# A change to a kernel

A Trainium2 kernel in raw Bass. Each change is traced through the code before it is run; then its result is given, and at the end why.

## The inputs

The reference program's inputs, by name, type and shape:

~~~text
x: float32 [8, 128, 128]
ctx_768: float32 [8, 128, 96]
L0_attn_W_in: float32 [128, 684]
L0_attn_W_out: float32 [256, 128]
L0_attn_dt_bias: float32 [4]
L0_attn_D_param: float32 [4]
L0_attn_Bn_g: float32 [64]
L0_attn_Bn_b: float32 [64]
L0_attn_Cn_g: float32 [64]
L0_attn_Cn_b: float32 [64]
L0_xattn_w_q: float32 [128, 1024]
L0_xattn_w_kv: float32 [96, 2048]
L0_xattn_w_out: float32 [1024, 128]
L0_xattn_b_out: float32 [128]
L0_ffn_w1: float32 [8, 512, 128]
L0_ffn_w2: float32 [8, 128, 256]
L0_ffn_router_w: float32 [8, 128]
L1_attn_W_qkv: float32 [384, 128]
L1_attn_b_qkv: float32 [384]
L1_attn_W_out: float32 [128, 128]
L1_attn_b_out: float32 [128]
L1_xattn_Wq: float32 [128, 1024]
L1_xattn_Wk: float32 [96, 1024]
L1_xattn_Wv: float32 [96, 1024]
L1_xattn_Wo: float32 [1024, 128]
L1_xattn_bo: float32 [128]
L1_xattn_q_down: float32 [128, 32]
L1_xattn_q_up: float32 [32, 1024]
L1_xattn_q_alpha: float32 [1]
L1_xattn_k_down: float32 [96, 32]
L1_xattn_k_up: float32 [32, 1024]
L1_xattn_k_alpha: float32 [1]
L1_xattn_v_down: float32 [96, 32]
L1_xattn_v_up: float32 [32, 1024]
L1_xattn_v_alpha: float32 [1]
L1_xattn_o_down: float32 [1024, 32]
L1_xattn_o_up: float32 [32, 128]
L1_xattn_o_alpha: float32 [1]
L1_xattn_Wk_ipa: float32 [96, 1024]
L1_xattn_Wv_ipa: float32 [96, 1024]
L1_ffn_w_router: float32 [128, 8]
L1_ffn_w_gating: float32 [128, 8]
L1_ffn_w_gate: float32 [8, 128, 512]
L1_ffn_w_up: float32 [8, 128, 512]
L1_ffn_w_down: float32 [8, 512, 128]
~~~

## The kernel

This version passes the check below. Parts that the changes do not touch are left out, as marked.

~~~python
from contextlib import ExitStack
import numpy as np
import concourse.bass as bass
from concourse import mybir
F32 = mybir.dt.float32
BF16 = mybir.dt.bfloat16
F32R = mybir.dt.float32r
ALU = mybir.AluOpType
ACT = mybir.ActivationFunctionType
AX = mybir.AxisListType.X
P = 128
NB = 8
D = 128
# ... lines 14 to 22 left out
NE = 8
# ... lines 24 to 37 left out
    def wait(self, n=None):
# ... lines 39 to 50 left out
        self.bank = [ctx.enter_context(nc.psum_tensor(f"bank{n}", [P, 512], F32)) for n in range(8)]
        self.x = sb("x", [P, NB + 1, D])
        self.ctx_t = sb("ctx_t", [DC, NB + 1, P])
        self.ident = sb("ident", [P, P])
# ... lines 55 to 182 left out
    upper, strict, after = (sb(n, [P, P]) for n in ("upper", "strict", "after"))
# ... lines 184 to 189 left out
        self.pg = pg
# ... lines 191 to 272 left out
        self.pg, self.KS = pg, P - IPA if layer else P
# ... lines 274 to 298 left out
        both = bc(self.m[:, :].unsqueeze(1), [P, 2, NH])
# ... lines 300 to 302 left out
class MixSteps:
    NI = NB * IPA
    def __init__(self, pg, ctx, start, last_banks):
        self.pg, self.w, self.start = pg, pg.cross_w[1], start
# ... lines 307 to 319 left out
        self.before = {u: uses[i - 2] for i, u in enumerate(uses) if i >= 2 and u not in self.own_bank}
# ... lines 321 to 336 left out
    def tensor_product(self, pe, c, h):
# ... lines 338 to 340 left out
        ps = self.bank(u)
# ... lines 342 to 345 left out
        else:
            mm = nc.tensor.matmul(ps[:, :], self.down_t[:, 1 + h, :], low["up_o"][:, :, :].rearrange("p i d -> p (i d)"),
# ... lines 348 to 358 left out
    def tensor_wq_t(self, pe, h):
# ... lines 360 to 362 left out
        for t in range(4):
            mm = self.pg.nc.tensor.transpose(self.bank(u)[:, t * P:(t + 1) * P], self.w["q"][:, (4 * h + t) * P:(4 * h + t + 1) * P],
                                             self.pg.ident[:, :])
        mm.then_inc(self.ready, 1)
    def tensor_keys(self, pe, n, h):
        pg, u = self.pg, f"K{n}{h}"
# ... lines 369 to 374 left out
    def tensor_x(self, pe):
        self.free_bank(pe, "x")
        pe.wait_ge(self.xn_ready, 2)
        for n in range(2):
            mm = self.pg.nc.tensor.transpose(self.bank("x")[:, n * P:(n + 1) * P], self.start.xn[n][:, :], self.pg.ident[:, :])
# ... lines 380 to 506 left out
        V, (st, mv, ve, _) = self.pg.nc.vector, self.start.norm
# ... lines 508 to 561 left out
def state_space_project(pg, fold0, zx, br, logd, past, now, upper, strict, after):
# ... lines 563 to 565 left out
    with ExitStack() as ctx:
        (var_ready, rstd_ready, xn_ready, xt_ready, xt_copied, zx_ready, small_ready, zx_copied,
         small_copied, bc_var_ready, bc_rstd_ready, masks0, masks_done, order_sem, sp_in, sp_exp, sp_one, sp_ln, sg_done,
         phase_in, phase_ready, trig_in, trig_done, adt_ready, dec_done, shift_in, shifted, silu_done, sel_done) = pg.sems("sp", (
            "var_ready rstd_ready xn_ready xt_ready xt_copied zx_ready small_ready zx_copied "
            "small_copied bc_var_ready bc_rstd_ready masks_zeroed masks_done order softplus_in softplus_exp softplus_one "
            "softplus_ln sigmoid_done phase_in phase_ready trig_in trig_done adt_ready decay_done shift_in shifted silu_done sel_done"))
        sb = lambda n, s: pg.sbuf("sp_" + n, s, ctx=ctx)
        w_in, gb, dtb, dpar = (pg.ssm[n] for n in ("w_in", "gb", "dtb", "dpar"))
# ... lines 575 to 606 left out
        def _(sp):
            pg.wait_loads(sp, "w_in")
# ... lines 609 to 636 left out
        def _(pe):
            for b in range(NB):
                pe.wait_ge(xn_ready, b + 1)
                nc.tensor.transpose(pg.bank[b // 4][:, (b % 4) * P:(b % 4 + 1) * P], xn[:, b, :],
                                    pg.ident[:, :]).then_inc(xt_ready, 1)
            fold0.tensor_transposes(pe)
            pg.wait_loads(pe, "w_in")
            for b in range(NB):
                pe.wait_ge(xt_copied, b // 4 + 1)
                if b >= 2:
                    pe.wait_ge(zx_copied, b - 1)
                nc.tensor.matmul(pg.bank[2 + b % 2][:, :], xt[:, b, :], w_in[:, 0:2 * DI],
# ... lines 649 to 654 left out
                nc.tensor.matmul(pg.bank[4 + b % 2][:, 0:NBC], xt[:, b, :], w_in[:, 2 * DI:],
# ... lines 656 to 676 left out
        def _(act):
            for h in range(2):
                fold0.scalar_context(act, h)
            for h in range(2):
                act.wait_ge(xt_ready, 4 * h + 4)
                nc.scalar.copy(xt[:, 4 * h:4 * h + 4, :].rearrange("p b l -> p (b l)"),
                               pg.bank[h][:, :]).then_inc(xt_copied, 1)
# ... lines 684 to 705 left out
            nc.scalar.activation(zx[:, :, 0:DI], zx[:, :, 0:DI], ACT.Silu).then_inc(silu_done, 1)
# ... lines 707 to 798 left out
def state_space_mix(pg, start, zx, br, logd, past, now, upper, strict, after):
    nc = pg.nc
    w_out = pg.ssm["w_out"]
    with ExitStack() as ctx:
        steps = MixSteps(pg, ctx, start, (pg.bank[2], pg.bank[3], pg.bank[0]))
        (rl_first, rl_in, bct_ready, bct_copied, cb_ready, lg_ready, cbm_done, e_done, g_done, xs_done, own_done, y_ready,
         summed, y_done, yt_ready, yt_copied, o_ready, x_done) = pg.sems("sm", (
            "first_triangles rl_in bct_ready bct_copied cb_ready decay_sum_ready cb_masked decay_done mix_ready xs_done own_done y_ready "
# ... lines 807 to 812 left out
        bc_ps, lg_ps, y_ps = pg.bank[0:2], pg.bank[2:4], pg.bank[4:6]
        out_ps = y_ps
# ... lines 815 to 832 left out
        def _(pe):
            def transpose_bc(n, p):
                for k in range(2):
                    nc.tensor.transpose(bc_ps[p][0:NS, k * P:(k + 1) * P], br[:, n, k, :], pg.ident[:, :]).then_inc(bct_ready, 1)
# ... lines 837 to 852 left out
            def turn(j, p, ahead, nxt):
# ... lines 854 to 857 left out
                for h in range(SH):
                    mm = nc.tensor.matmul(y_ps[p][:, h * NS:(h + 1) * NS], g[p][:, h, :], xs[p][:, h, :],
                                          start=True, stop=True)
                mm.then_inc(y_ready, 1)
# ... lines 862 to 866 left out
                for t in range(2):
                    mm = nc.tensor.transpose(y_ps[p][:, DI + t * P:DI + (t + 1) * P], y[p][:, t * P:(t + 1) * P],
                                             pg.ident[:, :])
# ... lines 870 to 882 left out
        def _(act):
# ... lines 884 to 894 left out
            def turn(j, p, ahead, nxt):
# ... lines 896 to 899 left out
                nc.scalar.copy(yt[p][:, :, :].rearrange("p t l -> p (t l)"), y_ps[p][:, DI:2 * DI]).then_inc(yt_copied, 1)
# ... lines 901 to 907 left out
        def _(dve):
# ... lines 909 to 925 left out
            def turn(j, p, ahead, nxt):
                t = t1[p][:, :, :].rearrange("p h n -> p (h n)")
                dve.wait_ge(y_ready, j + 1)
                dve.wait_ge(own_done, j + 1)
                V.tensor_tensor(t, y_ps[p][:, 0:DI], t, ALU.add).then_inc(summed, 1)
# ... lines 931 to 987 left out
def cross_attention(pg, layer, side, ffn, start):
# ... lines 989 to 992 left out
    with ExitStack() as ctx:
# ... lines 994 to 1058 left out
        before = {u: max([count[v] for v in uses[:i] if bank_of(v) == bank_of(u)], default=0) for i, u in enumerate(uses)}
# ... lines 1060 to 1138 left out
        def _(pe):
# ... lines 1140 to 1142 left out
            def x_transpose(n):
                if n < NB:
                    free_bank(("x", n, 0))
                    pe.wait_ge(xn_ready, n + 1 - DONE)
                    mm = nc.tensor.transpose(proj[0][:, 0:P], xn[n % 2][:, :], pg.ident[:, :])
# ... lines 1148 to 1260 left out
            def image_transpose(n):
                free_bank(("p", n, 0))
                pe.wait_ge(p2_ready, n + 1)
                nc.tensor.transpose(proj[0][0:NH * IPA, 0:P], s2[n % 2][:, :, :].rearrange("p h k -> p (h k)"),
                                    pg.ident[:, :]).then_inc(proj_ready, 1)
# ... lines 1266 to 1558 left out
class ImageProducts:
    def __init__(self, pg, ctx):
        self.pg, self.w = pg, pg.cross_w[1]
# ... lines 1562 to 1564 left out
        self.ps = self.vt_ps = pg.bank[6]
    def tensor_keys(self, pe):
        for t in range(NT):
            mm = self.pg.nc.tensor.matmul(self.ps[:, t * 64:(t + 1) * 64], self.w["wq_t"][:, t, :],
                                          self.w["img2"][1][:, t, :, :].rearrange("p g n -> p (g n)"), start=True, stop=True)
        mm.then_inc(self.qk_ready, 1)
    def tensor_values(self, pe):
        pe.wait_ge(self.qk_copied, 1)
        for t in range(NT):
            mm = self.pg.nc.tensor.matmul(self.ps[:, t * 64:(t + 1) * 64], self.w["o"][:, t, :],
                                          self.w["img2"][0][:, t, :, :].rearrange("p g n -> p (g n)"), start=True, stop=True)
        mm.then_inc(self.vw_ready, 1)
    def tensor_transposes(self, pe, half):
# ... lines 1578 to 1580 left out
        for b in range(4 * half, 4 * half + 4):
            mm = self.pg.nc.tensor.transpose(self.vt_ps[0:NH * IPA, (b % 4) * P:(b % 4 + 1) * P],
                                             self.vwb[:, b, :, :].rearrange("p h k -> p (h k)"), self.pg.ident[:, :])
        mm.then_inc(self.vt_ready, 1)
    def scalar_keys(self, act):
        act.wait_ge(self.qk_ready, 1)
        self.pg.nc.scalar.mul(self.w["qk_image"][:, :, :].rearrange("p b (h k) -> p b h k", k=IPA),
                              self.ps[:, :].rearrange("p (h b k) -> p b h k", h=NH, b=NB), HD ** -0.5).then_inc(self.qk_copied, 1)
    def scalar_values(self, act):
        act.wait_ge(self.vw_ready, 1)
        self.pg.nc.scalar.copy(self.vwb[:, :, :, :], self.ps[:, :].rearrange("p (h b k) -> p b h k", h=NH, b=NB)).then_inc(self.vw_copied, 1)
# ... lines 1592 to 1595 left out
class FoldSteps:
    KS = P - IPA
    def __init__(self, pg, start, first_banks, last_banks):
        self.pg, self.start, self.banks, self.last_banks, self.w = pg, start, first_banks, last_banks, pg.cross_w[1]
# ... lines 1600 to 1613 left out
        self.before = {(u, b): ([v for v, c in last[:i] if c == b] or [None])[-1] for i, (u, b) in enumerate(last)}
# ... lines 1615 to 1642 left out
    def tensor_values_t(self, pe, k, weights_copied):
# ... lines 1644 to 1647 left out
        for t in range(4 * k, 4 * k + 4):
            mm = self.pg.nc.tensor.transpose(self.bank(f"wv_t{k}")[:, (t % 4) * P:(t % 4) * P + DC], self.w["v"][:, t * P:(t + 1) * P],
                                             self.pg.ident[0:DC, 0:DC])
# ... lines 1651 to 1670 left out
    def tensor_x(self, pe, maxima_read, count):
        pe.wait_ge(maxima_read, count)
        pe.wait_ge(self.xn_ready, 2)
        for n in range(2):
            mm = self.pg.nc.tensor.transpose(self.bank("x")[:, n * P:(n + 1) * P], self.start.xn[n][:, :], self.pg.ident[:, :])
# ... lines 1676 to 1737 left out
        V, (st, mv, ve, _) = self.pg.nc.vector, self.start.norm
# ... lines 1739 to 1762 left out
def self_attention(pg, start):
# ... lines 1764 to 1769 left out
    with ExitStack() as ctx:
        (wt_ready, zeroed, wt_copied, bias_scaled, var_ready, rstd_ready, norm_order, xn_ready, xt_ready, xt_copied,
         q_ready, k_ready, v_ready, q_copied, k_copied, v_added, s_ready, s_read, nm_ready, nmt_ready, nmt_copied,
         st_ready, bias_added, exp_done, av_ready, av_copied, avt_ready, rinv_done, o_done, ot_ready, ot_copied,
         out_ready, bo_added, x_done) = pg.sems("sa", (
            "wt_ready zeroed wt_copied bias_scaled var_ready rstd_ready norm_order xn_ready xt_ready xt_copied "
# ... lines 1776 to 1791 left out
        xt_ps, nmt_ps = q_ps[:, 0:P], q_ps[:, P:P + P // 2].bitcast(BF16)[:, 0:P]
# ... lines 1793 to 1803 left out
        def _(pool):
# ... lines 1805 to 1811 left out
            def gather(n):
                for k in range(2):
                    nc.gpsimd.indirect_dma_start(gathered[:, n, k, :], None, pg.moe_y,
                                                 bass.IndirectOffsetOnAxis(ap=pg.moe_index[:, n, k:k + 1], axis=0)).then_inc(pg.moe_gathered[n], 16)
            for k in range(SparseFeedForward.OUT):
                pool.wait_ge(pg.moe_y_out[k], 16 * len(range(k, SparseFeedForward.TILES, SparseFeedForward.OUT)))
# ... lines 1818 to 1835 left out
        def _(pe):
            def x_transpose(n):
# ... lines 1838 to 1842 left out
                nc.tensor.transpose(xt_ps, xn[n % 2][:, :], pg.ident[:, :]).then_inc(xt_ready, 1)
            def project_q(n):
                pe.wait_ge(xt_copied, n + 1)
# ... lines 1846 to 1880 left out
            def max_transpose(n):
                pe.wait_ge(nm_ready, 2 * n + 2)
                pe.wait_ge(xt_copied, min(n + 3, NB))
# ... lines 1884 to 1921 left out
            def values_transpose(j):
                pe.wait_ge(av_copied, j + 1)
                pe.wait_ge(k_copied, min(j + 3, NB))
                for c in range(NCH):
                    mm = nc.tensor.transpose(avt[:, c * P:(c + 1) * P], av_sb[:, c * P:(c + 1) * P], pg.ident[:, :])
                mm.then_inc(avt_ready, 1)
            def out_transpose(j):
                pe.wait_ge(o_done, j + 1)
                pe.wait_ge(v_added, min(j + 4, NB))
                nc.tensor.transpose(ot_ps, on[:, :], pg.ident[:, :]).then_inc(ot_ready, 1)
# ... lines 1932 to 1937 left out
            for k in range(4):
                nc.tensor.transpose(score_t[0][:, k * P:(k + 1) * P], w_nat[:, k, :], pg.ident[:, :]).then_inc(wt_ready, 1)
            steps.tensor_values_t(pe, 0, wt_copied)
            image.tensor_keys(pe)
            steps.tensor_values_t(pe, 1, wt_copied)
# ... lines 1943 to 1947 left out
            pe.wait_ge(wt_copied, 3)
# ... lines 1949 to 2012 left out
        def _(act):
            def copy_xt(n):
                act.wait_ge(xt_ready, n + 1)
                if n >= 2:
                    act.wait_ge(v_ready, n - 1)
                nc.scalar.copy(xt[n % 2][:, :], xt_ps).then_inc(xt_copied, 1)
# ... lines 2019 to 2037 left out
            nc.scalar.mul(wqk[:, 0, :, 0:W], heads(0), SCALE).then_inc(wt_copied, 1)
            nc.scalar.copy(wqk[:, 1, :, 0:W], heads(1)).then_inc(wt_copied, 1)
            nc.scalar.copy(wvo[:, :, :].rearrange("p t d -> p (t d)"), score_t[0][:, 2 * P:4 * P]).then_inc(wt_copied, 1)
# ... lines 2041 to 2089 left out
        def _(dve):
# ... lines 2091 to 2105 left out
            def norm_apply(n):
                dve.wait_ge(rstd_ready, n + 1)
                if n >= 2:
                    dve.wait_ge(xt_ready, n - 1)
# ... lines 2110 to 2211 left out
class FeedForward:
    EARLY = NB - 2
    def __init__(self, pg, layer, ctx, side):
        self.pg, self.layer = pg, layer
# ... lines 2216 to 2219 left out
        (self.router_in, self.norm_order, self.var_ready, self.rstd_ready, self.xn_ready, self.xt_ready, self.xt_copied,
         self.low_ready, self.router_t_ready, self.router_t_copied, self.lg_ready, self.lg_read, self.sub_done, self.e_done,
         self.ones_done, self.lower_done, self.order_sem) = pg.sems(f"rt{layer}", (
            "weights_in norm_order var_ready rstd_ready xn_ready xt_ready xt_copied low_ready weights_transposed weights_copied "
            "logits_ready logits_read shifted exp_done ones_done lower_done order"))
        (self.w_in_even, self.w_in_odd, self.wt_ready, self.down_copied, self.w_high, self.w_low, self.gu_ready, self.act_done,
         self.h_done, self.y_ready, self.x_done) = pg.sems(f"ex{layer}", (
            "even_weights_in odd_weights_in weights_transposed down_copied weights_high weights_low gate_up_ready "
            "act_done h_done y_ready x_done"))
# ... lines 2229 to 2240 left out
    def sync_load(self, sp, e):
        a, p = self.pg.a, e % 2
        w_in = (self.w_in_even, self.w_in_odd)[p]
        if self.layer:
            sp.dma_start(self.gate_up[p][:, 0, :], a["L1_ffn_w_gate"][e]).then_inc(w_in, 16)
            sp.dma_start(self.gate_up[p][:, 1, :], a["L1_ffn_w_up"][e]).then_inc(w_in, 16)
            sp.dma_start(self.down[p][:, :, :], a["L1_ffn_w_down"][e].rearrange("(t p) d -> p t d", p=P)).then_inc(w_in, 16)
        else:
            sp.dma_start(self.w1[p][:, :, :], a["L0_ffn_w1"][e].rearrange("(t p) d -> p t d", p=P)).then_inc(w_in, 16)
            sp.dma_start(self.w2[p][:, :], a["L0_ffn_w2"][e]).then_inc(w_in, 16)
# ... lines 2251 to 2263 left out
        V = self.pg.nc.vector
# ... lines 2265 to 2272 left out
    def vector_apply(self, dve, b):
        dve.wait_ge(self.rstd_ready, b + 1)
        if b >= 2:
            dve.wait_ge(self.xt_copied, b - 1)
        self.pg.nc.vector.tensor_scalar(self.xn[b % 2][:, :], self.pg.x[:, b, :], self.mv[:, b, 0:1], self.rs[:, b:b + 1],
                                        ALU.subtract, ALU.mult).then_inc(self.xn_ready, 1)
    def tensor_transpose(self, pe, b, dst, ready):
        pe.wait_ge(self.xn_ready, b + 1)
        self.pg.nc.tensor.transpose(dst, self.xn[b % 2][:, :], self.pg.ident[:, :]).then_inc(ready, 1)
    def scalar_copy(self, act, b, src, ready, count, read):
        act.wait_ge(ready, count)
        self.pg.nc.scalar.copy(self.xt[:, b, :], src).then_inc(self.xt_copied, 1)
        self.pg.nc.scalar.copy(self.xs[0][:, b * P:(b + 1) * P], src).then_inc(read, 1)
    def gpsimd_low(self, pool, b, read, count):
        pool.wait_ge(self.xt_copied, b + 1)
# ... lines 2288 to 2290 left out
    def tensor_early_weights(self, pe, k, bank, ready):
        if k == 0:
            self.wait_weights(pe, 0)
            for t in range(2 * self.FT):
                mm = self.pg.nc.tensor.transpose(bank[:, t * P:(t + 1) * P], self.w1[0][:, t, :], self.pg.ident[:, :])
        else:
            for t in range(self.FT):
                mm = self.pg.nc.tensor.transpose(bank[:, t * P:(t + 1) * P], self.w2[0][:, t * P:(t + 1) * P], self.pg.ident[:, :])
# ... lines 2299 to 2318 left out
    def late_buffers(self, ctx, side, o, qk, vo):
# ... lines 2320 to 2331 left out
        bank = self.pg.bank
        self.y_ps, self.gate_ps, self.up_ps, self.wt_ps = bank[0:2], bank[2:2 + BK], bank[2 + BK:2 + 2 * BK], bank[6:8]
        self.lg_ps, self.router_ps = self.y_ps[1][:, 128:128 + NB * K * NE], self.y_ps[0][:, 128:128 + NE]
        self.xt_ps = [self.y_ps[b - self.EARLY][:, 0:P] for b in range(self.EARLY, NB)]
# ... lines 2336 to 2345 left out
    def sync(self, sp, early_ready, early_count):
        for e in range(2, NE):
            if self.layer:
                sp.wait_ge(self.y_ready, 2 * e - 2)
# ... lines 2350 to 2354 left out
    def gpsimd(self, pool):
# ... lines 2356 to 2363 left out
        if self.layer:
            for e in range(1, NE):
                if e >= 2:
                    pool.wait_ge(self.y_ready, 2 * e - 2)
# ... lines 2368 to 2371 left out
    def tensor(self, pe, last_sum):
        pg, layer, nc, K, FT, EARLY, BK = self.pg, self.layer, self.pg.nc, self.K, self.FT, self.EARLY, self.BK
        PER, TB, F = 2 * FT, HALF // P, FT * P
        xt, xs, w_router, down, high, low, h = self.xt, self.xs, self.w_router, self.down, self.high, self.low, self.h
        y_ps, gate_ps, up_ps, wt_ps, lg_ps, xt_ps = self.y_ps, self.gate_ps, self.up_ps, self.wt_ps, self.lg_ps, self.xt_ps
        wt_ready, w_low, gu_ready, h_done, y_ready, x_done = (self.wt_ready, self.w_low, self.gu_ready, self.h_done, self.y_ready,
                                                              self.x_done)
        down_copied, lg_read, lg_ready, late_copied, xt_copied, low_ready = (
            self.down_copied, self.lg_read, self.lg_ready, self.late_copied, self.xt_copied, self.low_ready)
        def transpose_weights(e):
# ... lines 2382 to 2386 left out
            for t in range(2 * FT):
                mm = nc.tensor.transpose(wt_ps[0][:, t * P:(t + 1) * P], self.w1[p][:, t, :], pg.ident[:, :])
            mm.then_inc(wt_ready, 1)
            for t in range(FT):
                mm = nc.tensor.transpose(wt_ps[1][:, t * P:(t + 1) * P], self.w2[p][:, t * P:(t + 1) * P], pg.ident[:, :])
            mm.then_inc(wt_ready, 1)
        def hidden(e, n, t):
            p, k = e % 2, PER * e + n * FT + t
            if k >= BK:
                pe.wait_ge(h_done, k - BK + 1)
            cols = slice(n * HALF, (n + 1) * HALF)
            for g, ps in enumerate((gate_ps, up_ps)):
                for q, (wp, xp) in enumerate(((low, 0), (high, 1), (high, 0))):
                    mm = nc.tensor.matmul(ps[k % BK][:, :], wp[p][:, g, t * P:(t + 1) * P], xs[xp][:, cols],
                                          start=(q == 0), stop=(q == 2))
            mm.then_inc(gu_ready, 1)
        def output(e, n):
            p = e % 2
            pe.wait_ge(h_done, PER * e + (n + 1) * FT)
            if e:
                pe.wait_ge(x_done, 2 * e - 1 + n)
            elif n:
                pe.wait_ge(lg_read, K)
            for b in range(TB):
                for t in range(FT):
                    mm = nc.tensor.matmul(y_ps[n][:, b * D:(b + 1) * D], h[n][:, t, b * P:(b + 1) * P],
                                          down[p][:, t, :], start=(t == 0), stop=(t == FT - 1))
            mm.then_inc(y_ready, 1)
# ... lines 2415 to 2419 left out
        for t in range(FT):
# ... lines 2421 to 2423 left out
            if t == 0:
                pe.wait_ge(last_sum, 7)
                self.tensor_transpose(pe, NB - 2, xt_ps[0], self.xt_ready)
        if not layer:
            transpose_weights(1)
        self.tensor_transpose(pe, NB - 1, xt_ps[1], self.xt_ready)
        if not layer:
            pe.wait_ge(late_copied, 1)
            nc.tensor.transpose(self.router_ps, self.w_nat[:, :], pg.ident[0:NE, 0:NE]).then_inc(self.router_t_ready, 1)
# ... lines 2433 to 2440 left out
        for n in range(2):
            output(0, n)
        for e in range(1, NE):
# ... lines 2444 to 2454 left out
            for n in range(2):
                output(e, n)
    def scalar(self, act):
        pg, layer, nc, K, FT, EARLY, BK = self.pg, self.layer, self.pg.nc, self.K, self.FT, self.EARLY, self.BK
        PER, TB, F = 2 * FT, HALF // P, FT * P
        s, high, down, lg = self.s, self.high, self.down, self.lg
        gate_ps, wt_ps, xt_ps = self.gate_ps, self.wt_ps, self.xt_ps
        wt_ready, down_copied, w_high, gu_ready, act_done, h_done, y_ready = (
            self.wt_ready, self.down_copied, self.w_high, self.gu_ready, self.act_done, self.h_done, self.y_ready)
        late_copied, sub_done, e_done = self.late_copied, self.sub_done, self.e_done
        def weights_high(e):
            p = e % 2
            if layer:
                self.wait_weights(act, e)
                if e >= 2:
                    act.wait_ge(y_ready, 2 * e - 2)
                nc.scalar.copy(high[p][:, :, :], self.gate_up[p][:, :, :]).then_inc(w_high, 1)
            else:
                act.wait_ge(wt_ready, 2 * e - 1)
                if e >= 2:
                    act.wait_ge(y_ready, 2 * e - 2)
# ... lines 2476 to 2478 left out
        def silu(e, k):
            i = PER * e + k
            act.wait_ge(gu_ready, i + 1)
            if i >= BK:
                act.wait_ge(h_done, i - BK + 1)
            nc.scalar.activation(s[i % BK][:, :], gate_ps[i % BK][:, :], ACT.Silu).then_inc(act_done, 1)
        def copy_late(b):
            self.scalar_copy(act, b, xt_ps[b - EARLY], self.xt_ready, b - EARLY + 1, late_copied)
# ... lines 2487 to 2507 left out
    def vector(self, dve):
        pg, layer, nc, K, FT, EARLY, BK = self.pg, self.layer, self.pg.nc, self.K, self.FT, self.EARLY, self.BK
# ... lines 2510 to 2512 left out
        y_ps, up_ps, lg_ps = self.y_ps, self.up_ps, self.lg_ps
        lg_ready, lg_read, sub_done, e_done, act_done, h_done, y_ready, x_done = (
            self.lg_ready, self.lg_read, self.sub_done, self.e_done, self.act_done, self.h_done, self.y_ready, self.x_done)
        order_sem = self.order_sem
        o, V = Order(dve, order_sem), nc.vector
# ... lines 2518 to 2550 left out
        def product(e, k):
            i = PER * e + k
            dve.wait_ge(act_done, i + 1)
            if e and k % FT == 0:
                dve.wait_ge(y_ready, 2 * e - 1 + k // FT)
            V.tensor_tensor(h[k // FT][:, k % FT, :], s[i % BK][:, :], up_ps[i % BK][:, :], ALU.mult).then_inc(h_done, 1)
        def add(e, n):
            dve.wait_ge(y_ready, 2 * e + n + 1)
            if e:
                dve.wait_ge(x_done, 2 * e + n - 1)
            for b in range(TB):
                ins = V.scalar_tensor_tensor(pg.x[:, n * TB + b, :], y_ps[n][:, b * D:(b + 1) * D],
# ... lines 2563 to 2566 left out
        for e in range(NE):
            for k in range(PER):
                if e == 0 and not layer and k == FT:
                    self.weights_low(dve, V, 1)
                product(e, k)
# ... lines 2572 to 2574 left out
                router_shift()
                router_weights()
                if not layer:
                    keep_two_largest()
            for n in range(2):
                add(e, n)
# ... lines 2581 to 2587 stand in the diff
        (self.router_in, self.weights_in, self.norm_order, self.var_ready, self.rstd_ready, self.xn_ready, self.consts, self.consts_done,
         self.zeroed, self.zero_in, self.order_sem, self.mask_ready, self.before_done, self.index_ready) = pg.sems("rt0", (
            "weights_in expert_weights_in norm_order var_ready rstd_ready xn_ready constants constants_done zeroed zeros_in order "
            "mask_ready before_done index_ready"))
        (self.wt_ready, self.wt_copied, self.late_xt, self.late_copied, self.late_lg, self.late_lg_copied, self.counts_ready,
# ... lines 2593 to 2601 stand in the diff
        some = lambda k, n, s, dt=F32: [sb(f"{n}{p}", s, dt) for p in range(k)]
        self.st, self.mv, self.ve, self.rs = sb("st", [P, NB, 6]), sb("mv", [P, NB, 2]), sb("ve", [P, NB]), sb("rs", [P, NB])
        self.xn, self.xt = some(4, "xn", [P, D]), some(2, "xt", [P, P])
        self.w_router = sb("w_router", [P, NE])
        self.wt = sb("wt", [P, NE * self.WEIGHT])
        self.lg, self.spare = sb("lg", [P, NB, NE]), sb("spare", [P, 1])
        self.chosen, self.mask, self.before = sb("chosen", [P, NB, 2, NE]), sb("mask", [P, NB, NE], BF16), sb("before", [P, NB, NE], BF16)
# ... lines 2609 to 2613 left out
        self.upto = sb("upto", [1, NE, NE])
        self.tile_no = sb("tile_no", [1, self.TILES])
        self.filled, self.tiles, self.ends = sb("filled", [1, NE, NE]), sb("tiles", [1, NE]), sb("ends", [1, NE])
        self.past, self.past_tiles = sb("past", [1, self.TILES, NE]), sb("past_tiles", [1, self.TILES, NE])
        self.expert, self.skipped = sb("expert", [1, self.TILES]), sb("skipped", [1, self.TILES])
# ... lines 2619 to 2627 stand in the diff
        self.w2 = natural[:, NE * 4 * D:NE * 6 * D].rearrange("p (e i) -> p e i", e=NE)
        self.exps, self.sums = qk[0][:, 0, 0:NB * NE].rearrange("p (b e) -> p b e", b=NB), qk[0][:, 1, 0:NB]
# ... lines 2630 to 2636 stand in the diff
            sp.dma_start(self.w_router[:, :], a["L0_ffn_router_w"].rearrange("e d -> d e")).then_inc(self.router_in, 16)
        sp.wait_ge(self.zeroed, 1)
        for table in (pg.moe_x, pg.moe_y):
            rows = table.rearrange("(p k r) d -> p k (r d)", p=P, k=8)
            for k in range(8):
                sp.dma_start(rows[:, k, :], self.wt[:, 0:self.BLOCKS * D // 8]).then_inc(self.zero_in, 16)
    def sync(self, sp, av_ready, count):
        a, pg = self.pg.a, self.pg
# ... lines 2645 to 2649 left out
        row = self.table_values(self.row_table, mybir.EngineType.SP, (self.BLOCKS - 1) * P)
        for k in range(4):
            sp.wait_ge(self.scattered[k], 64)
        for i in range(self.IN):
            self.load_tile(sp, i, row[i])
        for i in range(self.TILES):
            if i + self.IN < self.TILES:
                sp.wait_ge(self.xt_ready, i + 1)
                self.load_tile(sp, i + self.IN, row[i + self.IN])
            sp.wait_ge(self.y_copied, i + 1)
            sp.dma_start(pg.moe_y[bass.ds(row[i], P), :], self.y[i % self.OUT]).then_inc(pg.moe_y_out[i % self.OUT], 16)
    def table_values(self, table, engine, top):
        _, values = self.pg.nc.values_load_multi_w_load_instructions(
            table[0:1, 0:self.TILES], engines=[engine], min_val=0, max_val=top,
            skip_runtime_bounds_check_because="VectorE clamps every entry of the table")
        return values
    def load_tile(self, sp, i, row):
        sp.dma_start(self.x_in[i % self.IN], self.pg.moe_x[bass.ds(row, P), :]).then_inc(self.tile_in[i % self.IN], 16)
    def vector_stats(self, dve, b):
        V = self.pg.nc.vector
# ... lines 2670 to 2683 left out
    def tensor_transpose(self, pe, b, dst, ready):
        pe.wait_ge(self.xn_ready, b + 1)
        self.pg.nc.tensor.transpose(dst, self.xn[b % 4][:, :], self.pg.ident[:, :]).then_inc(ready, 1)
# ... lines 2687 to 2695 left out
        V = self.pg.nc.vector
# ... lines 2697 to 2701 left out
        V = self.pg.nc.vector
# ... lines 2703 to 2710 left out
        V = self.pg.nc.vector
# ... lines 2712 to 2715 left out
        with self.pg.nc.allow_low_precision(reason="whole numbers below 2 ** 24, one of eight is not zero"):
# ... lines 2717 to 2723 left out
    def gpsimd_constants(self, pool):
        g = self.pg.nc.gpsimd
        g.memset(self.wt[:, 0:self.BLOCKS * D // 8], 0.0).then_inc(self.zeroed, 1)
# ... lines 2727 to 2735 left out
        g.iota(self.tile_no[:, :], pattern=[[1, self.TILES]], base=0, channel_multiplier=0, **iota).then_inc(self.consts_done, 1)
# ... lines 2737 to 2751 left out
    def gpsimd_scatter(self, pool, b, places=(0, 1)):
        g, pg = self.pg.nc.gpsimd, self.pg
# ... lines 2754 to 2757 left out
        for k in places:
            g.indirect_dma_start(pg.moe_x, bass.IndirectOffsetOnAxis(ap=pg.moe_index[:, b, k:k + 1], axis=0), self.xn[b % 4][:, :],
# ... lines 2760 to 2769 left out
    def tensor_weights(self, pe, k, exp_done):
# ... lines 2771 to 2773 left out
        if k >= 2:
            pe.wait_ge(self.wt_copied, k - 1)
        for t in range(4):
            src = self.w1[:, k, t, :] if k < NE else self.w2[:, 2 * (k - NE) + t // 2, (t % 2) * P:(t % 2 + 1) * P]
            mm = self.pg.nc.tensor.transpose(self.w_ps[k % 2][:, t * P:(t + 1) * P], src, self.pg.ident[:, :])
        mm.then_inc(self.wt_ready, 1)
    def tensor(self, pe, exp_done):
        pg, nc = self.pg, self.pg.nc
        b6, b7 = NB - 2, NB - 1
        weights = lambda k: self.tensor_weights(pe, k, exp_done)
        position = lambda ps: ps[:, 0:NE]
# ... lines 2785 to 2806 left out
        offset = self.table_values(self.weight_table, mybir.EngineType.PE, (NE - 1) * self.WEIGHT)
        def x_transpose(i):
            pe.wait_ge(self.tile_in[i % self.IN], 16 * (i // self.IN + 1))
            if i >= 2:
                pe.wait_ge(self.xt_copied, i - 1)
# ... lines 2812 to 2847 stand in the diff
        def weights(k):
            act.wait_ge(self.wt_ready, k + 1)
            ps = self.w_ps[k % 2]
            if k < NE:
                ins = nc.scalar.copy(self.wt[:, k * self.WEIGHT:k * self.WEIGHT + 4 * P], ps[:, :])
            else:
                wt = self.wt[:, :].rearrange("p (e w) -> p e w", e=NE)
                ins = nc.scalar.copy(wt[:, 2 * (k - NE):2 * (k - NE) + 2, 4 * P:], ps[:, :].rearrange("p (e i) -> p e i", e=2))
            ins.then_inc(self.wt_copied, 1)
# ... lines 2857 to 2861 left out
        self.scalar_copy(act, NB - 1, self.late_x_ps[:, 0:P], self.late_xt, 2, self.late_copied)
        for k in range(9, 12):
            weights(k)
        act.wait_ge(self.sub_done, 1)
        nc.scalar.activation(self.exps, self.exps, ACT.Exp).then_inc(self.e_done, 1)
        nc.scalar.activation(self.spare[:, :], self.pg.zero[:, :], ACT.Silu).then_inc(self.preloaded, 1)
# ... lines 2868 to 2886 stand in the diff
            eng.wait_ge(self.pg.moe_y_out[i % self.OUT], 16 * (i // self.OUT))
        copy(self.y[i % self.OUT], self.y_ps[i % 2][:, 0:D]).then_inc(self.y_copied, 1)
    def vector(self, dve):
        pg, V = self.pg, self.pg.nc.vector
        b6, b7 = NB - 2, NB - 1
# ... lines 2892 to 2909 left out
        n = self.TILES
# ... lines 2911 to 2918 left out
        o.after(V.tensor_reduce(self.expert[:, :], self.past[:, :, :], AX, ALU.add))
        V.tensor_scalar(self.weight_table[:, 0:n], self.expert[:, :], NE - 1.0, float(self.WEIGHT), ALU.min, ALU.mult).then_inc(self.table_ready, 1)
        o.mark(V.tensor_reduce(self.skipped[:, :], self.past_tiles[:, :, :], AX, ALU.add))
        o.after(V.scalar_tensor_tensor(self.expert[:, :], self.expert[:, :], float(NE), self.tile_no[:, :], ALU.mult, ALU.add))
        o.after(V.tensor_tensor(self.expert[:, :], self.expert[:, :], self.skipped[:, :], ALU.subtract))
# ... lines 2924 to 2944 stand in the diff
                o.after(V.tensor_tensor(self.shares, self.chosen[:, :, :, :], bc(self.exps.unsqueeze(2), [P, NB, 2, NE]), ALU.mult))
                o.mark(V.reciprocal(self.sums, self.sums))
                o.after(V.tensor_reduce(pg.moe_weight[:, :, :], self.shares, AX, ALU.add))
                V.tensor_tensor(pg.moe_weight[:, :, :], pg.moe_weight[:, :, :], bc(self.sums.unsqueeze(2), [P, NB, 2]),
                                ALU.mult).then_inc(pg.moe_weighted, 1)
class TransposedFeedForward(FeedForward):
# ... lines 2951 to 2958 left out
    def late_buffers(self, ctx, side, o, qk, vo):
# ... lines 2960 to 2971 left out
        flat = [t[:, :, :].rearrange("p h d -> p (h d)") for t in vo]
        self.cw_all = [flat[0][:, 1024 * k:1024 * (k + 1)] for k in range(2)]
        self.acc, self.cw_t = flat[1][:, 0:1024], flat[1][0:NE, 1024:2048]
        bank = self.pg.bank
        self.y_ps, self.gate_ps, self.up_ps, misc = bank[0:2], bank[2:4], bank[4:7], bank[7]
        self.xt_ps, self.lg_ps, self.cwt_ps = [misc[:, 0:P], misc[:, P:2 * P]], misc[:, 2 * P:3 * P], misc[0:NE, :]
# ... lines 2978 to 3045 left out
        nc, V = self.pg.nc, self.pg.nc.gpsimd
# ... lines 3047 to 3063 left out
    def tensor(self, pe, last_sum):
        pg, nc, K = self.pg, self.pg.nc, self.K
        FT, PER, N, LAG, TB = self.FT, self.PER, self.N, self.LAG, HALF // P
        xs, (dh, dl) = self.xs, self.down_parts
        def hidden(i):
# ... lines 3069 to 3072 left out
            for g, ps in enumerate((self.gate_ps[i % 2], self.up_ps[i % 3])):
                if g == 0 and i >= 2:
                    pe.wait_ge(self.act_done, i - 1)
                if g == 1 and i >= 3:
                    pe.wait_ge(self.h_done, i - 2)
                for q, (wp, xp) in enumerate(((self.low, 0), (self.high, 1), (self.high, 0))):
                    mm = nc.tensor.matmul(ps[:, :], wp[p][:, g, t * P:(t + 1) * P], xs[xp][:, cols], start=(q == 0), stop=(q == 2))
            mm.then_inc(self.gu_ready, 1)
        def output(i):
            e, n, t = self.split(i)
            p = e % 2
            if i % PER == 0:
                pe.wait_ge(self.d_low, e + 1)
            if e and t == 0:
                pe.wait_ge(self.scaled, 2 * e - 1 + n)
            pe.wait_ge(self.split_done, i + 1)
            for q, (wp, hp) in enumerate(((dl, self.h_high), (dh, self.h_low), (dh, self.h_high))):
                mm = nc.tensor.matmul(self.y_ps[n][:, :], wp[p][:, t, :], hp[i % 4], start=(t == 0 and q == 0), stop=(t == FT - 1 and q == 2))
            mm.then_inc(self.out_done, 1)
# ... lines 3092 to 3097 left out
        def transpose_weights(n):
# ... lines 3099 to 3102 left out
            for b in range(TB):
                mm = nc.tensor.transpose(self.cwt_ps[:, b * P:(b + 1) * P], self.cw[:, n * TB + b, :], pg.ident[:, :])
            mm.then_inc(self.cwt_ready, 1)
        def turn_back(m, part):
            b0, n = self.turns[m]
            for b in range(n):
                cols = slice((b0 + b) % TB * P, ((b0 + b) % TB + 1) * P)
                src = self.tmp[b0 // TB][:, cols] if part else self.acc[:, (b0 + b) * P:(b0 + b + 1) * P]
                mm = nc.tensor.matmul(self.turned_ps[m][:, b * P:(b + 1) * P], src, pg.ident[:, :], start=(part == 0 and b == 0),
# ... lines 3112 to 3117 left out
        self.tensor_transpose(pe, NB - 2, self.xt_ps[0], self.xt_ready)
        hidden(2)
        pe.wait_ge(self.late_copied, 1)
        self.tensor_transpose(pe, NB - 1, self.xt_ps[1], self.xt_ready)
        hidden(3)
        logits()
        output(0)
        pe.wait_ge(self.low_ready, NB)
        for i in range(4, N):
            hidden(i)
            output(i - LAG)
            if i in (6, 7):
                transpose_weights(i - 6)
        output(N - 3)
# ... lines 3132 to 3135 left out
        for i in range(N - 2, N):
            output(i)
# ... lines 3138 to 3143 left out
    def scalar(self, act):
        nc, N, PER = self.pg.nc, self.N, self.PER
        s, lg = self.s, self.lg
        def silu(i):
# ... lines 3148 to 3150 left out
            nc.scalar.activation(s[i % 4], self.gate_ps[i % 2][:, :], ACT.Silu).then_inc(self.act_done, 1)
        def high(i):
            act.wait_ge(self.h_done, i + 1)
# ... lines 3154 to 3156 left out
        def copy_late(b):
            self.scalar_copy(act, b, self.xt_ps[b - self.EARLY], self.xt_ready, b - self.EARLY + 1, self.late_copied)
# ... lines 3159 to 3184 left out
    def vector(self, dve):
        pg, V, K, N, FT, PER = self.pg, self.pg.nc.vector, self.K, self.N, self.FT, self.PER
        s, lg, mx, sm, pr, total = self.s, self.lg, self.mx, self.sm, self.pr, self.total
        o = Order(dve, self.order_sem)
        def product(i):
            dve.wait_ge(self.act_done, i + 1)
            V.tensor_tensor(s[i % 4], s[i % 4], self.up_ps[i % 3][:, :], ALU.mult).then_inc(self.h_done, 1)
# ... lines 3192 to 3194 left out
        def scale(e, n):
# ... lines 3196 to 3200 left out
            V.tensor_tensor(self.tmp[n] if e else self.acc[:, cols], self.y_ps[n][:, :], self.cw_all[e % 2][:, cols],
                            ALU.mult).then_inc(self.scaled, 1)
        def scale_last():
# ... lines 3204 to 3206 left out
            for m in range(2):
                cols = slice(HALF // 2 * m, HALF // 2 * (m + 1))
                V.tensor_tensor(self.tmp[1][:, cols], self.y_ps[1][:, cols], self.cw_all[(NE - 1) % 2][:, HALF:][:, cols],
# ... lines 3210 to 3236 left out
        product(0)
        self.vector_apply(dve, NB - 1)
        for i in range(1, N):
            if i == N - 1:
                scale(NE - 1, 0)
            product(i)
# ... lines 3243 to 3256 left out
def routed_rows(pg, ctx):
    blocks, sparse = SparseFeedForward.BLOCKS, SparseFeedForward
    pg.moe_x, pg.moe_y = (pg.nc.dram_tensor(f"moe_{n}_dram", (blocks * P, D), F32, kind="Internal").ap() for n in "xy")
    pg.moe_index, pg.moe_weight = pg.sbuf("moe_index", [P, NB, 2], mybir.dt.int32, ctx=ctx), pg.sbuf("moe_weight", [P, NB, 2], ctx=ctx)
    pg.moe_y_tile = pg.sbuf("moe_y_tile", [P, sparse.OUT, D], ctx=ctx)
    pg.moe_y_out = pg.sems("moe", " ".join(f"y_out{k}" for k in range(sparse.OUT)))
    pg.moe_gathered = pg.sems("moe", " ".join(f"gathered{b}" for b in range(NB)))
    (pg.moe_weighted,) = pg.sems("moe", "weighted")
# ... lines 3265 to 3267 left out
        pg = Program(nc, ctx, early_ctx, cross0_ctx, a, out)
# ... lines 3269 to 3313 left out
~~~

## The check

Each version is built for the chip and then run in the instruction-level simulator with its race detector on. The run must end, and the outputs must be finite and agree with the reference within bounds. A version can fail by a data race, a semaphore race, a deadlock, NaN or inf, wrong values, a read of memory that it has not written, or a refusal by the build. The simulator fills memory that was never written with NaN and refuses most reads of bytes that still belong to an earlier tile.

## Change 1, to the kernel above

~~~diff
--- before.py
+++ after.py
@@ -2581,7 +2581,7 @@
 class SparseFeedForward:
     BLOCKS = 72
     TILES = 23
-    IN, OUT = 6, 4
+    IN, OUT, HID = 6, 4, 3
     WEIGHT = 6 * P
     def __init__(self, pg, ctx, side):
         self.pg = pg
@@ -2593,9 +2593,9 @@
          self.preloaded, self.sub_done, self.e_done, self.table_ready, self.alibi_done) = pg.sems("rl0", (
             "weights_transposed weights_copied late_x_transposed late_x_copied late_logits late_logits_copied counts_ready "
             "preloaded shifted exp_done table_ready alibi_done"))
-        (self.xt_ready, self.xt_copied, self.hid_ready, self.silu_done, self.h_done, self.ht_ready, self.ht_copied, self.y_ready,
+        (self.xt_ready, self.xt_copied, self.w_copied, self.gate_ready, self.up_ready, self.silu_done, self.ht_done, self.y_ready,
          self.y_copied) = pg.sems("ex0", (
-            "xt_ready xt_copied hidden_ready silu_done h_done h_transposed ht_copied y_ready y_copied"))
+            "xt_ready xt_copied w_copied gate_ready up_ready silu_done ht_done y_ready y_copied"))
         self.scattered = pg.sems("sc0", "scattered0 scattered1 scattered2 scattered3")
         self.tile_in = pg.sems("ti0", " ".join(f"tile_in{k}" for k in range(self.IN)))
         sb = lambda n, s, dt=F32: pg.sbuf(f"ff0_{n}", s, dt, ctx=ctx, side=side)
@@ -2619,9 +2619,10 @@
         self.row_table, self.weight_table = (sb(n, [1, self.TILES + 1], mybir.dt.int32) for n in ("row_table", "weight_table"))
     def late_buffers(self, ctx, side, o, qk, vo):
         flat = [t[:, :, :].rearrange("p h d -> p (h d)") for t in o]
-        self.s, self.h, self.ht = ([flat[0][:, 512 * i + 256 * k:512 * i + 256 * (k + 1)] for k in range(2)] for i in range(3))
+        self.s, self.ht = ([flat[0][:, 768 * i + 256 * k:768 * i + 256 * (k + 1)] for k in range(self.HID)] for i in range(2))
         self.x_in = [flat[1][:, P * k:P * (k + 1)] for k in range(self.IN)]
         self.x_t = [flat[1][:, P * k:P * (k + 1)] for k in range(self.IN, self.IN + 2)]
+        self.w_in = [flat[1][:, 1024 + 4 * P * k:1024 + 4 * P * (k + 1)] for k in range(2)]
         self.y = [self.pg.moe_y_tile[:, k, :] for k in range(self.OUT)]
         natural = self.pg.vo0[:, 0:3, :, :].rearrange("p b h e -> p (b h e)")
         self.w1 = natural[:, 0:NE * 4 * D].rearrange("p (e t d) -> p e t d", e=NE, t=4)
@@ -2630,7 +2631,7 @@
         self.shares = qk[0][:, 2, 0:2 * NB * NE].rearrange("p (b s e) -> p b s e", b=NB, s=2)
         bank = self.pg.bank
         self.w_ps, self.late_ps, self.late_x_ps, self.totals_ps = bank[3:5], bank[0], bank[5], bank[1]
-        self.xt_ps, self.hid_ps, self.ht_ps, self.y_ps = bank[0:2], bank[2:4], bank[6:8], bank[4:6]
+        self.xt_ps, self.hid_ps, self.y_ps = bank[0:2], (*bank[2:4], bank[6]), bank[4:6]
     def sync_early(self, sp):
         a, pg = self.pg.a, self.pg
         with pg.nc.allow_non_contiguous_dma("router weights"):
@@ -2812,36 +2813,32 @@
             nc.tensor.transpose(self.xt_ps[i % 2][:, 0:P], self.x_in[i % self.IN], pg.ident[:, :]).then_inc(self.xt_ready, 1)
         def hidden(i):
             pe.wait_ge(self.xt_copied, i + 1)
-            pe.wait_ge(self.wt_copied, 12)
-            if i >= 2:
-                pe.wait_ge(self.h_done, i - 1)
-            nc.tensor.matmul(self.hid_ps[i % 2][:, :], self.x_t[i % 2], self.wt[:, bass.ds(offset[i], 4 * P)], start=True,
-                             stop=True).then_inc(self.hid_ready, 1)
-        def h_transpose(i):
-            pe.wait_ge(self.h_done, i + 1)
-            if i >= 2:
-                pe.wait_ge(self.ht_copied, i - 1)
-            for t in range(2):
-                mm = nc.tensor.transpose(self.ht_ps[i % 2][:, t * P:(t + 1) * P], self.h[i % 2][:, t * P:(t + 1) * P], pg.ident[:, :])
-            mm.then_inc(self.ht_ready, 1)
+            pe.wait_ge(self.w_copied, i + 1)
+            if i >= self.HID:
+                pe.wait_ge(self.ht_done, i - self.HID + 1)
+            for t in range(4):
+                mm = nc.tensor.matmul(self.hid_ps[i % self.HID][:, t * P:(t + 1) * P], self.w_in[i % 2][:, t * P:(t + 1) * P],
+                                      self.x_t[i % 2], start=True, stop=True)
+                if t % 2:
+                    mm.then_inc(self.up_ready if t == 3 else self.gate_ready, 1)
         def output(i):
-            pe.wait_ge(self.ht_copied, i + 1)
+            if i == 0:
+                pe.wait_ge(self.wt_copied, 12)
+            pe.wait_ge(self.ht_done, i + 1)
             if i >= 2:
                 pe.wait_ge(self.y_copied, i - 1)
             for t in range(2):
-                mm = nc.tensor.matmul(self.y_ps[i % 2][:, 0:D], self.ht[i % 2][:, t * P:(t + 1) * P],
+                mm = nc.tensor.matmul(self.y_ps[i % 2][:, 0:D], self.ht[i % self.HID][:, t * P:(t + 1) * P],
                                       self.wt[:, bass.ds(offset[i] + (4 + t) * P, P)], start=(t == 0), stop=(t == 1))
             mm.then_inc(self.y_ready, 1)
         x_transpose(0)
-        for i in range(self.TILES + 2):
+        for i in range(self.TILES + 1):
             if i + 1 < self.TILES:
                 x_transpose(i + 1)
             if i < self.TILES:
                 hidden(i)
-            if 1 <= i <= self.TILES:
-                h_transpose(i - 1)
-            if i >= 2:
-                output(i - 2)
+            if i:
+                output(i - 1)
     def scalar(self, act):
         nc = self.pg.nc
         act.wait_ge(self.zero_in, 16 * 16)
@@ -2868,19 +2865,19 @@
         def copy_x(i):
             act.wait_ge(self.xt_ready, i + 1)
             if i >= 2:
-                act.wait_ge(self.hid_ready, i - 1)
+                act.wait_ge(self.up_ready, i - 1)
             nc.scalar.copy(self.x_t[i % 2], self.xt_ps[i % 2][:, 0:P]).then_inc(self.xt_copied, 1)
         copy_x(0)
-        for i in range(self.TILES + 2):
+        for i in range(self.TILES + 1):
             if i + 1 < self.TILES:
                 copy_x(i + 1)
             if i < self.TILES:
-                act.wait_ge(self.hid_ready, i + 1)
-                if i >= 2:
-                    act.wait_ge(self.h_done, i - 1)
-                nc.scalar.activation(self.s[i % 2], self.hid_ps[i % 2][:, 0:2 * P], ACT.Silu).then_inc(self.silu_done, 1)
-            if i >= 2:
-                self.copy_y(act, nc.scalar.copy, i - 2)
+                act.wait_ge(self.gate_ready, i + 1)
+                if i >= self.HID:
+                    act.wait_ge(self.ht_done, i - self.HID + 1)
+                nc.scalar.activation(self.s[i % self.HID], self.hid_ps[i % self.HID][:, 0:2 * P], ACT.Silu).then_inc(self.silu_done, 1)
+            if i:
+                self.copy_y(act, nc.scalar.copy, i - 1)
     def copy_y(self, eng, copy, i):
         eng.wait_ge(self.y_ready, i + 1)
         if i >= self.OUT:
@@ -2924,21 +2921,23 @@
         V.tensor_scalar(self.row_table[:, 0:n], self.expert[:, :], float(self.BLOCKS - 1), float(P), ALU.min, ALU.mult).then_inc(self.table_ready, 1)
         o.after(V.tensor_reduce(self.mx[:, :], self.lg[:, :, :], AX, ALU.max))
         V.tensor_tensor(self.exps, self.lg[:, :, :], bc(self.mx[:, :].unsqueeze(2), [P, NB, NE]), ALU.subtract).then_inc(self.sub_done, 1)
+        offset = self.table_values(self.weight_table, mybir.EngineType.DVE, (NE - 1) * self.WEIGHT)
+        dve.wait_ge(self.wt_copied, 12)
+        def copy_w(i):
+            if i >= 2:
+                dve.wait_ge(self.up_ready, i - 1)
+            V.tensor_copy(self.w_in[i % 2], self.wt[:, bass.ds(offset[i], 4 * P)]).then_inc(self.w_copied, 1)
         def product(i):
             dve.wait_ge(self.silu_done, i + 1)
-            if i >= 2:
-                dve.wait_ge(self.ht_ready, i - 1)
-            V.tensor_tensor(self.h[i % 2], self.s[i % 2], self.hid_ps[i % 2][:, 2 * P:4 * P], ALU.mult).then_inc(self.h_done, 1)
-        def copy_h(i):
-            dve.wait_ge(self.ht_ready, i + 1)
-            if i >= 2:
-                dve.wait_ge(self.y_ready, i - 1)
-            V.tensor_copy(self.ht[i % 2], self.ht_ps[i % 2][:, 0:2 * P]).then_inc(self.ht_copied, 1)
-        for i in range(n + 1):
-            if i < n:
-                product(i)
-            if i >= 1:
-                copy_h(i - 1)
+            dve.wait_ge(self.up_ready, i + 1)
+            if i >= self.HID:
+                dve.wait_ge(self.y_ready, i - self.HID + 1)
+            V.tensor_tensor(self.ht[i % self.HID], self.s[i % self.HID], self.hid_ps[i % self.HID][:, 2 * P:4 * P], ALU.mult).then_inc(self.ht_done, 1)
+        copy_w(0)
+        for i in range(n):
+            if i + 1 < n:
+                copy_w(i + 1)
+            product(i)
             if i == 1:
                 dve.wait_ge(self.e_done, 1)
                 o.mark(V.tensor_reduce(self.sums, self.exps, AX, ALU.add))
~~~

### Trace

1. The diff, in order.
   - `HID = 3` is added. Semaphores `hid_ready, h_done, ht_ready, ht_copied` give way to `w_copied, gate_ready, up_ready, ht_done`; tuple and string hold nine names each.
   - `late_buffers`: `s` and `ht` become three slots each in `flat[0]`, `h` goes, and `w_in` takes `flat[1]` columns 1024 to 2047. `hid_ps` is banks 2, 3, 6; `ht_ps` goes.
   - PE: `hidden` issues four matmuls into one bank with two increments, `h_transpose` goes, and `output` runs one trip behind.
   - ACT: `copy_x` waits `up_ready`, silu waits `gate_ready`, and `copy_y` runs one trip behind.
   - DVE: table values are loaded, then `copy_w` and the new `product` run.

2. Columns. `s` occupies 768*0 + 256*k, so 0 to 767; `ht` occupies 768 to 1535. The old `ht` also ended at 1024 + 512 = 1536, so `flat[0]` is not outgrown. In `flat[1]`, `x_in` is 0 to 767, `x_t` is 768 to 1023, and `w_in` is 1024 to 1535 and 1536 to 2047, with no overlap. The shape and earlier use of `o[1]` are in lines left out, so its end at 2048 is undecided.

3. Do the values still come out? `w_in` slice t is [D, 128 features] and serves as lhsT, with `x_t` as [D, rows], so each result is [features, rows]. Slices t = 0, 1 are gate and t = 2, 3 are up. Thus `s` is silu of gate transposed, and `ht` has features on partitions. `output` takes `ht` slice t as lhsT against `wt` at `offset + (4 + t) * P`, the same contraction as before. Each hidden matmul is a whole group with start and stop, so a later clear of the bank's written bits costs nothing. The arithmetic holds.

4. The weights wait left `hidden`. Can hidden(0) write bank 2 or hidden(1) write bank 3 while `w_ps[0]` = bank 3 is still being copied? DVE runs `dve.wait_ge(self.wt_copied, 12)` before copy_w(0), and hidden(0) waits `w_copied` >= 1. All twelve weight copies therefore precede hidden(0) by that chain. `output(0)` reads `wt` after its own wait for 12. Closed.

5. Slot reuse, by hand.
   - Trip 0: hidden(0) needs xt_copied 1 and w_copied 1, writes bank 2, and leaves gate_ready 1, up_ready 1. Silu(0) fills `s[0]`; product(0) needs silu_done 1 and up_ready 1.
   - Trip 3: hidden(3) reuses bank 2 and waits `ht_done` >= 1, which is product(0). Silu(3) waits the same before `s[0]`. Product(3) waits `y_ready` >= 1, which is output(0) having read `ht[0]`.
   - Trip 10: copy_w(11) waits `up_ready` >= 10, which is hidden(9), the last reader of `w_in[1]`. copy_x(11) waits the same for `x_t[1]`.
   - Last, trip 23: only output(22) and copy_y(22) run; `ht_done` reaches 23 and y_copied 23.
   The storage distances fit.

6. Is there a cycle? At trip i, PE needs copy_x(i) and copy_w(i), both issued one trip earlier on their engines. Output(i-1) needs product(i-1), whose deepest wait is output(i-4). The moved DVE wait for wt_copied 12 follows the `sub_done` increment, so ACT passes its own wait. In this range `e_done` at trip 1 depends only on `sub_done`. No cycle appears.

7. The DVE table load. `weight_table` is written by VectorE itself, with `.then_inc(self.table_ready, 1)`; `self.table_values(self.weight_table, mybir.EngineType.DVE, ...)` has no direct wait on it. Could the registers be read before the write lands? Several `o.after(...)` calls stand between, ending with the one on `self.mx`. The body of `Order` is left out. If `after` waits for that later instruction, as its use before dependent reads suggests, VectorE's strict FIFO puts the table write before it. This remains a lesser doubt.

8. Bank use inside one `hidden`. The line is
   `if t % 2: mm.then_inc(self.up_ready if t == 3 else self.gate_ready, 1)`.
   For i = 0, matmuls t = 0 and 1 fill bank 2 columns 0 to 255, and the second posts gate_ready = 1. Matmuls t = 2 and 3 then write columns 256 to 511 of the same bank, on all 128 partitions. Bank 2 holds 512 fp32 columns, so this is one 2 KiB bank.

9. Does anything hold ACT back until t = 3? ACT's waits are `act.wait_ge(self.gate_ready, i + 1)` and, for i >= 3, `ht_done` >= i - 2, which concerns an older product. Before silu(0) come copy_x(0) and copy_x(1); copy_x(1) needs only xt_ready 2, from a transpose issued before hidden(0). `up_ready` appears on ACT only in copy_x(i + 1), with value i, which is hidden(i - 1). Nothing orders silu(i) with t = 2 and t = 3 of hidden(i).

10. Do the disjoint columns excuse it? The Trainium skill's PSUM page says a TensorE write and a ScalarE read on the same bank and 32-partition quadrant collide even at disjoint columns, and that guarding must be by bank and quadrant. Silu reads `hid_ps[i % 3][:, 0:2 * P]` across all partitions, all four quadrants shared with the writes. The old code posted `hid_ready` after a single matmul covering the whole bank, so ACT could not start early. Here gate_ready opens the bank while two matmuls remain. This happens on all 23 trips.

11. The remaining bank pairs. Product reads the up half after both silu_done and up_ready, so ACT and PE are finished there. Output(0) writes bank 4 after all weight copies. Output(1) uses bank 5, whose late x copy precedes weights 9 to 11 on ACT's queue. Bank 6 is first written by hidden(2), later than the old first transpose into it; its earlier readers are in lines left out. These give no second finding.

12. Weighing. The slot counts, the arithmetic and the end of the loops hold; `Order` and the history of `o[1]` stay unseen. The fault with every line printed is ACT reading a hidden bank on `gate_ready` while PE still writes its upper half. Trip 0 already reaches it. The forecast is a bank conflict reported as a data race.

Verdict before the run: it fails with a data race (chance of passing: 8 in 100).

### Result

The version failed with a data race.

~~~text
PsumBankConflict: PSUM bank conflict (core 0): Activation READ(bank2) and the earlier PE WRITE(bank2) both use PSUM bank 2, partitions 0-31, and nothing orders them: the earlier instruction is PE instruction #1029 and engine Activation is only synchronized with PE instructions through #1027.
Prior Instruction I-2921 :  PE Matmult out=[dt.float32@bank2_set+384:[[512, 128], [1, 128]]] in=[dt.float32@sb_ca0_o1_set+768:[[2048, 128], [1, 128]], dt.float32@sb_ca0_o1_set+1408:[[2048, 128], [1, 128]]] start_tensor_calc=True stop_tensor_calc=True tile_size=(128, 128) tile_position=(0, 0)  update:S[ex0_up_ready]++1
Current Instruction I-3707 : ACT Activation wait:S[ex0_gate_ready]>=1 out=[dt.float32@sb_ca0_o0_set:[[2048, 128], [1, 256]]] in=[dt.float32@bank2_set:[[512, 128], [1, 256]], 0, 1, 0] func=ActivationFunctionType.Silu  update:S[ex0_silu_done]++1
~~~

## Trying a fix

Steps 8 to 10 found this fault. Activation I-3707 is silu(0), released by `ex0_gate_ready` >= 1 and covered through PE #1027; PE #1029, I-2921, is t = 3 at bank2+384, posting `ex0_up_ready`. Silu must wait for that count, which follows all four matmuls.

~~~diff
--- before.py
+++ after.py
@@ -2873,5 +2873,5 @@
                 copy_x(i + 1)
             if i < self.TILES:
-                act.wait_ge(self.gate_ready, i + 1)
+                act.wait_ge(self.up_ready, i + 1)
                 if i >= self.HID:
                     act.wait_ge(self.ht_done, i - self.HID + 1)
~~~

Count i + 1 of `up_ready` is posted by t = 3 of hidden(i), after the other three matmuls, so the bank is quiet when silu reads it. The next writer, hidden(i + 3), waits for product(i), which follows silu(i). No cycle arises, since hidden(i) needs nothing of silu(i). `gate_ready` is left without a waiter, which should be harmless. The unseen history of `o[1]` and bank 6, and the body of `Order`, remain the risks. Chance of passing: 88 in 100.

The patched version passed the check.

The pass confirms that silu, held for `up_ready` at i + 1, no longer meets the matmuls of its own hidden(i); the patched version was not run on a chip. This cures the fault. It gives up the early silu beside t = 2 and t = 3, which the split signal allowed, and leaves `gate_ready` raised with no printed waiter. The forecast's `o[1]`, bank 6 and `Order` risks rested on left-out lines.

## Why change 1 failed

The deciding rule is on the Trainium skill's PSUM page: two engines are kept apart by bank and quadrant, not by address. Before the change, one matmul covering the whole bank raised `hid_ready`, so no write of that group was left when silu started. A chip could be harmed too, if the read and the later matmuls overlap in time (not run): the page measured a TensorE write against a ScalarE read at disjoint columns, with status 1004 and colliding reads mostly wrong.

The trace in hindsight. Steps 8 to 10 decided it, and they hold: the message shows that pair at trip 0.

Step 2's doubt about the end of `o[1]` is settled, though its earlier use stays unseen: the message gives `sb_ca0_o1_set` rows of 2048, so `w_in` ends exactly at the row's end. Step 7 rested on the unseen `Order`, and step 11 left bank 6's earlier readers open. The patched version keeps the table load and still uses bank 6, and the check raised nothing; that settles neither for the chip.

To carry over. When a change lets a reader start after part of a PSUM bank is filled, check that the matmuls still to come write another bank or other quadrants, or are held until the read is done; disjoint columns do not keep two different engines apart.
